# A change to a kernel

A Trainium2 kernel in raw Bass. Each change is traced through the code before it is run; then its result is given, and at the end why.

## The inputs

The reference program's inputs, by name, type and shape:

~~~text
x: float32 [1, 256, 256]
ctx_1024: float32 [1, 4096, 256]
fside_BxSxS2_0: float32 [1, 256, 4096]
mask_BxSxS2_ik1: int32 [1, 256, 4096]
mask_Bx1xS2_bf1: bool [1, 1, 4096]
L0_xattn_wq_k: float32 [256, 256]
L0_xattn_wq_b: float32 [256]
L0_xattn_wk_k: float32 [256, 256]
L0_xattn_wk_b: float32 [256]
L0_xattn_wv_k: float32 [256, 256]
L0_xattn_wv_b: float32 [256]
L0_xattn_wo_k: float32 [256, 256]
L0_xattn_wo_b: float32 [256]
L0_attn_Wq: float32 [256, 256]
L0_attn_Wk: float32 [256, 256]
L0_attn_Wv: float32 [256, 256]
L0_attn_Wo: float32 [256, 256]
L0_ffn_router_w: float32 [256, 8]
L0_ffn_router_b: float32 [8]
L0_ffn_expert_w: float32 [8, 256, 256]
L0_ffn_expert_b: float32 [8, 256]
L1_xattn_wq_kernel: float32 [256, 256]
L1_xattn_wq_bias: float32 [256]
L1_xattn_wk_kernel: float32 [256, 256]
L1_xattn_wk_bias: float32 [256]
L1_xattn_wv_kernel: float32 [256, 256]
L1_xattn_wv_bias: float32 [256]
L1_xattn_wo_kernel: float32 [256, 256]
L1_xattn_wo_bias: float32 [256]
L1_attn_g: float32 [1, 1, 256]
L1_attn_b: float32 [1, 1, 256]
L1_attn_w_qkv: float32 [256, 3072]
L1_attn_w_out: float32 [1024, 256]
L1_attn_b_out: float32 [256]
L1_ffn_Wg: float32 [8, 256]
L1_ffn_W1: float32 [8, 512, 256]
L1_ffn_W2: float32 [8, 256, 512]
L1_ffn_W3: float32 [8, 512, 256]
L2_xattn_Wk: float32 [256, 256]
L2_xattn_bk: float32 [256]
L2_xattn_Wv: float32 [256, 256]
L2_xattn_bv: float32 [256]
L2_xattn_Wq: float32 [256, 256]
L2_xattn_bq: float32 [256]
L2_xattn_Wo: float32 [256, 256]
L2_xattn_bo: float32 [256]
L2_attn_W1: float32 [256, 256]
L2_attn_b1: float32 [256]
L2_attn_W2: float32 [256, 256]
L2_attn_b2: float32 [256]
L2_attn_W3: float32 [256, 256]
L2_attn_b3: float32 [256]
L2_attn_W4: float32 [256, 256]
L2_attn_b4: float32 [256]
L2_ffn_Wg: float32 [8, 256, 256]
L2_ffn_Wu: float32 [8, 256, 256]
L2_ffn_Wd: float32 [8, 256, 256]
L2_ffn_Wr: float32 [256, 8]
L2_ffn_temperature: float32 [1]
L3_xattn_Wq: float32 [256, 256]
L3_xattn_bq: float32 [256]
L3_xattn_Wk: float32 [256, 256]
L3_xattn_bk: float32 [256]
L3_xattn_Wv: float32 [256, 256]
L3_xattn_bv: float32 [256]
L3_xattn_Wo: float32 [256, 256]
L3_xattn_bo: float32 [256]
L3_attn_gamma: float32 [256]
L3_attn_beta: float32 [256]
L3_attn_Wg: float32 [256, 256]
L3_attn_bg: float32 [256]
L3_attn_Wc: float32 [256, 256]
L3_attn_bc: float32 [256]
L3_ffn_w1: float32 [256, 1024]
L3_ffn_b1: float32 [1024]
L3_ffn_w2: float32 [1024, 256]
L3_ffn_b2: float32 [256]
~~~

## The kernel

This version passes the check below. Parts that the changes do not touch are left out, as marked.

~~~python
import math
from contextlib import ExitStack
import concourse.bass as bass
from concourse import mybir
F32 = mybir.dt.float32
BF16 = mybir.dt.bfloat16
I32 = mybir.dt.int32
U32 = mybir.dt.uint32
U8 = mybir.dt.uint8
ALU = mybir.AluOpType
ACT = mybir.ActivationFunctionType
AX = mybir.AxisListType
P = 128
D = 256
NT = 256
QT = NT // P
CT = D // P
KEYS = 4096
KT = KEYS // P
H = 16
HD = D // H
LAYERS = 4
CHUNK = 512
NCHUNK = KEYS // CHUNK
GROUP = 4
NGROUP = KT // GROUP
# ... lines 27 to 33 stand in the diff
E = 8
EPS = 1e-5
PARTS_BESIDE = [3, 2, 2]
PAIRS = [(k, q) for k, n in enumerate(PARTS_BESIDE) for q in range(n)]
R_MAX = 96
R_MASK = R_MAX + 3
ROW_AT = [HD * i for i in range(6)] + [R_MASK + 1]
# ... lines 41 to 44 left out
class Sems:
    def __init__(self, nc, ctx, prefix):
        self.nc, self.prefix, self.made = nc, prefix, {}
        ctx.callback(self.clear)
# ... lines 49 to 56 left out
class Chain:
    def __init__(self, eng, sem):
        self.eng, self.sem, self.n = eng, sem, 0
    def __call__(self, ins):
        self.n += 1
        ins.then_inc(self.sem, 1)
        self.eng.wait_ge(self.sem, self.n)
def wait_apart(eng, sem, value, least):
    value = value if isinstance(value, int) else eng.to_reg(value)
    eng.wait_ge(sem, least)
    eng.wait_ge(sem, value)
class Count:
    def __init__(self):
        self.n = 0
# ... lines 71 to 75 left out
def norm_dve(c, dve, S, src, dst, n=0):
    for t in range(QT):
        dve.bn_stats(c.stats[:, t, :], src[:, t, :]).then_inc(S("norm_stats"), 1)
# ... lines 79 to 82 left out
    dve.tensor_scalar(c.var[:, :], c.moments[:, :, 1], EPS, None, ALU.add).then_inc(S("norm_var"), 1)
    dve.wait_ge(S("norm_rstd"), n + 1)
    for t in range(QT):
        dve.tensor_scalar(dst[:, t, :], src[:, t, :], c.moments[:, t, 0:1], c.rstd[:, t:t + 1],
                          ALU.subtract, ALU.mult).then_inc(S("norm_done"), 1)
def norm_pool(c, pool, S, n=0):
    pool.wait_ge(S("norm_var"), n + 1)
    pool.tensor_tensor(c.rstd[:, :], c.var[:, :], c.minus_half[:, :], ALU.pow).then_inc(S("norm_rstd"), 1)
def turn_pe(c, pe, S, src, bank, name):
    for ct in range(CT):
        for t in range(QT):
            ins = pe.transpose(c.ps[:, bank, ct * NT + t * P:ct * NT + (t + 1) * P],
                               src[:, t, ct * P:(ct + 1) * P], c.ident[:, :])
    ins.then_inc(S(name), 1)
def keep_warm(c, pe, n, bank=7):
    for _ in range(n):
        pe.matmul(c.ps[:, bank, :], c.identb[:, :], c.idle[:, :], start=True, stop=True)
def by_tokens_pe(c, pe, out, srcT, w, bias, n_ct=CT):
    for t in range(QT):
        if bias is not None:
            pe.matmul(out[t], c.ones[0:1, 0:P], bias, start=True, stop=False)
        for ct in range(n_ct):
            ins = pe.matmul(out[t], srcT[:, ct, t * P:(t + 1) * P], w[:, ct, :],
                            start=(ct == 0 and bias is None), stop=(ct == n_ct - 1))
    return ins
def add_stream_dve(c, dve, S, bank):
# ... lines 109 to 308 stand in the diff
        self.kop = ctx.enter_context(c.nc.sbuf_tensor("kop", [P, UNROLL, KEYS], BF16))
        self.vraw = ctx.enter_context(c.nc.sbuf_tensor("vraw", [P, UNROLL, KT * HD], F32))
        self.S = Sems(c.nc, ctx, "ops")
    def load_piece(self, eng, l, h, piece):
        u = h % UNROLL
        if piece < len(PAIRS):
            at = ROW_AT[piece]
# ... lines 316 to 320 left out
    def load(self, eng, l, h):
        for piece in range(len(PAIRS) + 1):
            self.load_piece(eng, l, h, piece)
    def load_first(self, eng, l):
        for h in range(UNROLL):
            self.load(eng, l, h)
    def load_q(self, eng, sem, heads):
# ... lines 328 to 333 stand in the diff
        S = Sems(nc, ctx, f"q{l}")
        sb = lambda name, shape, dt: ctx.enter_context(nc.sbuf_tensor(f"{name}_q{l}", shape, dt))
        qf = sb("qf", [P, CT * NT], F32)
        rest = sb("qrest", [P, 2, CT * NT], F32)
        qp = sb("qp", [P, 3, CT * NT], BF16)
        raw8 = sb("raw8", [1, KEYS], U8) if l == KEYED else None
        neg_row = sb("neg_row", [1, KEYS], BF16) if l == KEYED else None
        block = ctx.enter_context(nc.Block())
        @block.vector
        def _(dve):
            norm_dve(c, dve, S, c.x, c.xn)
            dve.memset(c.qop[96:P, :, :], 0.0).then_inc(S("qop_set"), 1)
            link = Chain(dve, S("q_step"))
            dve.wait_ge(S("q_scaled"), CT)
# ... lines 348 to 350 left out
            dve.tensor_tensor(qp[:, 2, :], rest[:, 0, :], qp[:, 1, :], ALU.subtract).then_inc(S("q_split"), 1)
        @block.gpsimd
        def _(pool):
            norm_pool(c, pool, S)
            if l == KEYED:
                pool.wait_ge(S("keymask_loaded"), 16)
                pool.wait_ge(S("norm_rstd"), 1)
                pool.tensor_scalar(neg_row[:, :], raw8[:, :], -1.0, -NEG, ALU.add, ALU.mult).then_inc(S("neg_made"), 1)
        @block.tensor
        def _(pe):
            keep_warm(c, pe, NORM_FILL)
            pe.wait_ge(S("norm_done"), QT)
            turn_pe(c, pe, S, c.xn, 0, "x_turned")
            pe.wait_ge(S("xT_ready"), 1)
            for mt in range(CT):
# ... lines 366 to 368 left out
                ins.then_inc(S("q_psum"), 1)
        @block.scalar
        def _(act):
            act.wait_ge(S("x_turned"), 1)
            act.activation(c.xT[:, :, :], c.ps[:, 0, :].rearrange("p (t n) -> p t n", t=CT), ACT.Copy)\
               .then_inc(S("xT_ready"), 1)
            for mt in range(CT):
                act.wait_ge(S("q_psum"), mt + 1)
                act.activation(qf[:, mt * NT:(mt + 1) * NT], c.ps[:, 1 + mt, 0:NT], ACT.Identity,
                               bias=c.bq[:, l, mt:mt + 1], scale=Q_SCALE).then_inc(S("q_scaled"), 1)
        @block.sync
        def _(sp):
            if l == KEYED:
                sp.dma_start(raw8[:, :], c.a["mask_keys"]).then_inc(S("keymask_loaded"), 16)
            sp.wait_ge(S("q_split"), 1)
            for part in range(3):
                sp.dma_start(c.qparts.rearrange("(s t e) h q -> s (e h) t q", s=3, t=CT)[part, :, :, :],
                             qp[:, part, :].rearrange("p (t q) -> p t q", t=CT)).then_inc(S("q_stored"), 16)
            sp.wait_ge(S("q_stored"), 48)
            sp.wait_ge(S("qop_set"), 1)
            c.ops.load_q(sp, c.ops.S("q_first"), slice(0, UNROLL))
            if l == KEYED:
                sp.dma_start(c.qop[R_MASK:R_MASK + 1, :, :], c.ops.kop[R_MAX:R_MAX + 1, 0, :]
                             .rearrange("o (h q) -> o h q", h=H)).then_inc(S("mask_placed"), 16)
# ... lines 393 to 397 left out
def attend(c, l, by_query, weighted, load_next=None):
    nc = c.nc
    SC = QT * NCHUNK
    W = 2 if weighted else 4
    NP = 2 * W
    AHEAD = 30 if weighted else 24
# ... lines 404 to 407 left out
    ops, kop, qop, vraw = c.ops, c.ops.kop, c.qop, c.ops.vraw
    with ExitStack() as ctx:
        S = Sems(nc, ctx, f"att{l}")
        sb = lambda name, shape, dt: ctx.enter_context(nc.sbuf_tensor(f"{name}_a{l}", shape, dt))
# ... lines 412 to 422 left out
        block = ctx.enter_context(nc.Block())
# ... lines 424 to 446 left out
        def _(pe):
            slots = Count()
            def loaded(h):
# ... lines 450 to 700 left out
        S = Sems(nc, ctx, f"o{l}")
        block = ctx.enter_context(nc.Block())
        @block.tensor
        def _(pe):
            turn_pe(c, pe, S, c.att, 0, "att_turned")
            pe.wait_ge(S("attT_ready"), 1)
            by_tokens_pe(c, pe, [c.ps[:, 1, t * D:(t + 1) * D] for t in range(QT)], c.xT, c.wo[:, :, :],
                         None).then_inc(S("out_psum"), 1)
        @block.scalar
        def _(act):
            act.wait_ge(S("att_turned"), 1)
            act.activation(c.xT[:, :, :], c.ps[:, 0, :].rearrange("p (t n) -> p t n", t=CT), ACT.Copy)\
               .then_inc(S("attT_ready"), 1)
        @block.vector
        def _(dve):
            dve.wait_ge(S("out_psum"), 1)
            add_stream_dve(c, dve, S, 1)
def turn_act(c, act, S, bank=0, n=0):
# ... lines 719 to 723 left out
def by_channels_pe(c, pe, out, w, srcT, bias=None, n_ct=CT):
    if bias is not None:
        pe.matmul(out, bias, c.ones[0:1, 0:NT], start=True, stop=False)
    for ct in range(n_ct):
        ins = pe.matmul(out, w(ct), srcT[:, ct, :], start=(ct == 0 and bias is None), stop=(ct == n_ct - 1))
# ... lines 729 to 732 left out
    def __init__(self, c, ctx):
        self.c = c
        self.S = Sems(c.nc, ctx, "taylor_w")
        sb = lambda name, shape: ctx.enter_context(c.nc.sbuf_tensor(f"t_{name}", shape, F32))
        self.wq = sb("wq", [P, CT, 4 * P])
        self.wk = sb("wk", [P, CT, 4 * P])
        self.wv = sb("wv", [P, CT, D])
        self.wo = sb("wo", [P, CT, D])
    def load(self, sp):
        for tile, name in ((self.wq, "q"), (self.wk, "k"), (self.wv, "v"), (self.wo, "o")):
            sp.dma_start(tile[:, :, :], tiles(self.c.a[f"t_w{name}"])).then_inc(self.S(name), 16)
# ... lines 744 to 747 left out
        S = Sems(nc, ctx, "taylor")
        sb = lambda name, shape, dt: ctx.enter_context(nc.sbuf_tensor(f"t_{name}", shape, dt))
        wq, wk, wv, wo = weights.wq, weights.wk, weights.wv, weights.wo
# ... lines 751 to 757 left out
        block = ctx.enter_context(nc.Block())
        @block.sync
        def _(sp):
            c.ops.load_first(sp, 1)
        @block.gpsimd
        def _(pool):
            norm_pool(c, pool, S)
            pool.memset(vop[:, :, :, HD:32], 0.0).then_inc(S("vop_zero"), 1)
            pool.wait_ge(S("vop_zero"), 1)
            pool.memset(vop[:, :, :, HD:HD + 1], 1.0).then_inc(S("vop_ones"), 1)
# ... lines 768 to 877 left out
    def __init__(self, c, ctx):
        self.c = c
        self.S = Sems(c.nc, ctx, "first_w")
        sb = lambda name, shape: ctx.enter_context(c.nc.sbuf_tensor(f"f_{name}", shape, F32))
        self.router = sb("router", [P, CT, E])
        self.router_b = sb("router_b", [P, E])
        self.bias = sb("bias", [E, D])
        self.w = sb("w", [P, E, CT, D])
    def load(self, sp):
        a = self.c.a
        sp.dma_start(self.router[:, :, :], tiles(a["f_router"])).then_inc(self.S("router"), 16)
        sp.dma_start(self.router_b[:, :], a["f_router_b"].to_broadcast((P, E))).then_inc(self.S("router_b"), 16)
        sp.dma_start(self.bias[:, :], a["f_bias"]).then_inc(self.S("bias"), 16)
        for e in range(E):
            sp.dma_start(self.w[:, e, :, :], tiles(a["f_w"][e, :, :])).then_inc(self.S(f"expert{e}"), 16)
# ... lines 893 to 896 left out
        S = Sems(nc, ctx, "first")
        sb = lambda name, shape, dt: ctx.enter_context(nc.sbuf_tensor(f"f_{name}", shape, dt))
# ... lines 899 to 909 left out
        block = ctx.enter_context(nc.Block())
        @block.gpsimd
        def _(pool):
            norm_pool(c, pool, S)
# ... lines 914 to 993 left out
def turn_scaled_act(c, act, S, gb, bank=0):
    act.wait_ge(S("turned"), 1)
    act.wait_ge(S("scales"), 16)
    for ct in range(CT):
# ... lines 998 to 1011 left out
        S = Sems(nc, ctx, "frames")
        sb = lambda name, shape, dt: ctx.enter_context(nc.sbuf_tensor(f"m_{name}", shape, dt))
# ... lines 1014 to 1020 left out
        mask = sb("mask", [P, 3 * P], F32)
# ... lines 1022 to 1030 left out
        block = ctx.enter_context(nc.Block())
        cols = [slice(0, P), slice(P, 3 * P)]
# ... lines 1033 to 1286 left out
    def __init__(self, c, ctx):
        self.c = c
        self.S = Sems(c.nc, ctx, "choose")
        sb = lambda name, shape, dt: ctx.enter_context(c.nc.sbuf_tensor(f"e_{name}", shape, dt))
        self.router = sb("router", [P, CT, E], F32)
        self.w1 = sb("w1", [P, E, CT, self.HIDDEN], F32)
    def load_group(self, sp, n, w, g, name):
        src = self.c.a[f"e_w{n}"].rearrange("e (t p) n -> p (e t) n", p=P)
# ... lines 1295 to 1303 left out
    w1, S = weights.w1, weights.S
# ... lines 1305 to 1312 left out
        sb = lambda name, shape, dt: ctx.enter_context(nc.sbuf_tensor(f"e_{name}", shape, dt))
# ... lines 1314 to 1339 left out
        block = ctx.enter_context(nc.Block())
        @block.sync
        def _(sp):
            for g in range(G):
                weights.load_group(sp, 3, w3, g, "up")
            for g in range(G):
                weights.load_group(sp, 2, w2, g, "down")
# ... lines 1347 to 1487 left out
        self.S = Sems(c.nc, ctx, "plain_w")
        sb = lambda name, shape: ctx.enter_context(c.nc.sbuf_tensor(f"s_{name}", shape, F32))
        self.w = sb("w", [P, 4, CT, D])
        self.bqk = sb("bqk", [P, 2, CT])
        self.bv = sb("bv", [P, D])
        self.bo = sb("bo", [P, D])
    def load(self, sp):
        a = self.c.a
        sp.dma_start(self.bqk[:, :, :], a["s_bqk"]).then_inc(self.S("bqk"), 16)
        sp.dma_start(self.bv[:, :], a["s_bv"].to_broadcast((P, D))).then_inc(self.S("bv"), 16)
        sp.dma_start(self.bo[:, :], a["s_bo"].to_broadcast((P, D))).then_inc(self.S("bias_loaded"), 16)
        for k in range(4):
            sp.dma_start(self.w[:, k, :, :], tiles(a["s_w"][k, :, :])).then_inc(self.S("weights"), 16)
def plain_attention(c, weights):
    nc = c.nc
    SCALE = D ** -0.5
    with ExitStack() as ctx:
        S = Sems(nc, ctx, "plain")
        sb = lambda name, shape, dt: ctx.enter_context(nc.sbuf_tensor(f"s_{name}", shape, dt))
        w = weights.w
        bq = sb("bq", [P, CT], F32)
# ... lines 1509 to 1517 left out
        block = ctx.enter_context(nc.Block())
        @block.sync
        def _(sp):
            c.ops.load_first(sp, 3)
# ... lines 1522 to 1525 left out
            pool.tensor_scalar(bq[:, :], weights.bqk[:, 0, :], SCALE, None, ALU.mult).then_inc(S("bias_scaled"), 1)
# ... lines 1527 to 1606 left out
        self.S = Sems(c.nc, ctx, "zone_w")
        sb = lambda name, shape: ctx.enter_context(c.nc.sbuf_tensor(f"z_{name}", shape, F32))
# ... lines 1609 to 1613 left out
    def load(self, sp):
        sp.dma_start(self.router[:, :, :], tiles(self.c.a["z_router"])).then_inc(self.S("router"), 16)
        sp.dma_start(self.temp[:, :], self.c.a["z_temp"].to_broadcast((P, 1))).then_inc(self.S("router"), 16)
        load_experts(self.c, sp, self.S, "z", self.w1, self.w3, self.w2)
# ... lines 1618 to 1623 left out
        S = Sems(nc, ctx, "zone")
        sb = lambda name, shape, dt: ctx.enter_context(nc.sbuf_tensor(f"z_{name}", shape, dt))
# ... lines 1626 to 1630 left out
        picked, second, share = te("picked"), te("second"), te("share")
# ... lines 1632 to 1638 left out
        block = ctx.enter_context(nc.Block())
        @block.gpsimd
        def _(pool):
            norm_pool(c, pool, S)
# ... lines 1643 to 1703 left out
class LastWeights:
# ... lines 1705 to 1707 left out
        self.S = Sems(c.nc, ctx, "last_w")
        sb = lambda name, shape: ctx.enter_context(c.nc.sbuf_tensor(name, shape, F32))
# ... lines 1710 to 1716 left out
    def load(self, sp):
        a, S = self.c.a, self.S
# ... lines 1719 to 1726 left out
def recurrence(c, weights):
    nc = c.nc
    with ExitStack() as ctx:
        S = Sems(nc, ctx, "gru")
        sb = lambda name, shape, dt: ctx.enter_context(nc.sbuf_tensor(f"r_{name}", shape, dt))
# ... lines 1732 to 1739 left out
        block = ctx.enter_context(nc.Block())
        @block.gpsimd
        def _(pool):
            pool.wait_ge(S("norm_var"), 2)
            pool.tensor_tensor(rstd[:, :, :], var[:, :, :], c.minus_half[:, :].unsqueeze(1).to_broadcast((P, 2, QT)), ALU.pow)\
                .then_inc(S("norm_rstd"), 1)
# ... lines 1746 to 1760 left out
        def _(act):
# ... lines 1762 to 1764 left out
            for ct in range(CT):
                act.activation(c.xT[:, ct, :], c.ps[:, 0, ct * NT:(ct + 1) * NT], ACT.Identity,
                               scale=weights.r_gb[:, 0, ct:ct + 1], bias=weights.r_gb[:, 1, ct:ct + 1])\
                   .then_inc(S("xT_ready"), 1)
            act.wait_ge(weights.S("gate_bias"), 16)
            for m in range(CT):
                act.wait_ge(S("z_psum"), m + 1)
                act.activation(z[:, m, :], c.ps[:, 1 + m, 0:NT], ACT.Sigmoid,
                               bias=weights.r_bias[:, 0, m:m + 1]).then_inc(S("z_ready"), 1)
# ... lines 1774 to 1808 left out
def feed_forward(c, weights):
    nc = c.nc
    HT = weights.HIDDEN // P
    with ExitStack() as ctx:
        S = Sems(nc, ctx, "ffn")
        sb = lambda name, shape, dt: ctx.enter_context(nc.sbuf_tensor(f"g_{name}", shape, dt))
# ... lines 1815 to 1817 left out
        block = ctx.enter_context(nc.Block())
        @block.gpsimd
        def _(pool):
            norm_pool(c, pool, S)
            pool.wait_ge(weights.S("b2"), 16)
            pool.wait_ge(S("norm_done"), QT)
            pool.tensor_tensor(c.x[:, :, :], c.x[:, :, :], weights.b2[:, :].unsqueeze(1).to_broadcast((P, QT, D)), ALU.add)\
                .then_inc(S("bias_added"), 1)
        @block.tensor
        def _(pe):
            keep_warm(c, pe, NORM_FILL)
            pe.wait_ge(S("norm_done"), QT)
            turn_pe(c, pe, S, c.xn, 0, "turned")
            pe.wait_ge(S("xT_ready"), 1)
# ... lines 1832 to 1841 left out
        def _(act):
            act.activation(warm[:, :], c.ones[:, 0:1], ACT.Gelu).then_inc(S("table"), 1)
# ... lines 1844 to 1850 left out
        def _(dve):
            norm_dve(c, dve, S, c.x, c.xn)
            dve.wait_ge(S("out_psum"), 1)
            dve.wait_ge(S("bias_added"), 1)
            add_stream_dve(c, dve, S, 7)
def program(nc, a, out, steps=None):
    ctx = ExitStack()
    with ctx:
        c = Core()
        c.nc, c.a = nc, a
        sb = lambda name, shape, dt: ctx.enter_context(nc.sbuf_tensor(name, shape, dt))
        c.ps = ctx.enter_context(nc.psum_tensor("ps", [P, 8, 512], F32))
        c.x = sb("x", [P, QT, D], F32)
        c.xn = sb("xn", [P, QT, D], F32)
        c.xT = sb("xT", [P, CT, NT], F32)
        c.att = sb("att", [P, QT, D], F32)
        c.bq = sb("bq", [P, LAYERS, CT], F32)
        c.bo = sb("bo", [P, D], F32)
        c.wq = sb("wq", [P, CT, D], F32)
        c.wo = sb("wo", [P, CT, D], F32)
        c.ident = sb("ident", [P, P], F32)
        c.identb = sb("identb", [P, P], BF16)
        c.fold = sb("fold", [P, 32], F32)
        c.idle = sb("idle", [P, CHUNK], BF16)
        c.ones = sb("ones", [P, NT], F32)
        c.minus_half = sb("minus_half", [P, QT], F32)
        c.tri = sb("tri", [P, 3 * P], F32)
        c.den16 = sb("den16", [P, 32], F32)
        c.count8 = sb("count8", [P, E], F32)
        c.count8_i = sb("count8_i", [P, E], I32)
        c.stats = sb("stats", [P, QT, 6], F32)
        c.moments = sb("moments", [P, QT, 2], F32)
        c.var = sb("var", [P, QT], F32)
        c.rstd = sb("rstd", [P, QT], F32)
        c.kparts = nc.dram_tensor("kparts", (LAYERS, 3, D, KEYS), BF16).ap()
# ... lines 1886 to 1905 stand in the diff
        with ExitStack() as beside:
            weights = ChosenExperts(c, beside)
            frames(c, weights.load_first)
            experts_choose(c, weights)
        with ExitStack() as beside:
            for_plain, for_zone = PlainWeights(c, beside), ZoneWeights(c, beside)
            def load_next(sp):
# ... lines 1913 to 1923 left out
def cross(c, l, by_query, weighted, load_next=None):
    with c.nc.sbuf_tensor(f"qop{l}", [P, H, NT], BF16) as c.qop:
        queries(c, l)
        attend(c, l, by_query, weighted, load_next)
    project_out(c, l)
def store(c, out):
    nc = c.nc
    with ExitStack() as ctx:
        S = Sems(nc, ctx, "end")
        block = ctx.enter_context(nc.Block())
        @block.sync
        def _(sp):
            sp.dma_start(out.rearrange("(t p) d -> p t d", p=P), c.x[:, :, :]).then_inc(S("stored"), 16)
            sp.wait_ge(S("stored"), 16)
# ... lines 1938 to 1949 left out
def lay_out(inputs, np):
    i = {k: np.asarray(v) for k, v in inputs.items()}
    stack = lambda names, turn=(): np.ascontiguousarray(
        np.stack([i[n].T if n in turn else i[n] for n in names]))
    names = {"q": ["L0_xattn_wq_k", "L1_xattn_wq_kernel", "L2_xattn_Wq", "L3_xattn_Wq"],
             "k": ["L0_xattn_wk_k", "L1_xattn_wk_kernel", "L2_xattn_Wk", "L3_xattn_Wk"],
             "v": ["L0_xattn_wv_k", "L1_xattn_wv_kernel", "L2_xattn_Wv", "L3_xattn_Wv"],
             "o": ["L0_xattn_wo_k", "L1_xattn_wo_kernel", "L2_xattn_Wo", "L3_xattn_Wo"]}
    bias = {w: [f"L0_xattn_w{w}_b", f"L1_xattn_w{w}_bias", f"L2_xattn_b{w}", f"L3_xattn_b{w}"] for w in "qkvo"}
# ... lines 1959 to 1965 stand in the diff
    out["gT"] = np.ascontiguousarray(i["fside_BxSxS2_0"][0].T)
    out["mask"] = i["mask_BxSxS2_ik1"][0]
    out["maskT"] = np.ascontiguousarray(i["mask_BxSxS2_ik1"][0].T)
    out["mask_keys"] = np.ascontiguousarray(i["mask_Bx1xS2_bf1"][0]).view(np.uint8)
    for w in "qk":
# ... lines 1971 to 1997 left out
    bq = np.stack([turned_heads(i[n]) for n in bias["q"]])
# ... lines 1999 to 2001 left out
~~~

## The check

Each version is built for the chip and then run in the instruction-level simulator with its race detector on. The run must end, and the outputs must be finite and agree with the reference within bounds. A version can fail by a data race, a semaphore race, a deadlock, NaN or inf, wrong values, a read of memory that it has not written, or a refusal by the build. The simulator fills memory that was never written with NaN and refuses most reads of bytes that still belong to an earlier tile.

## Change 1, to the kernel above

~~~diff
--- before.py
+++ after.py
@@ -27,7 +27,6 @@
 UNROLL = 4
 Q_SCALE = float(HD) ** -0.5
 KEYED = 2
-PRIMED = 1
 NORM_FILL, FOLD_FILL, TOP_FILL = 16, 6, 28
 SOFTMAX_FILL, SCAN_FILL = 12, 12
 NEG = -(2.0 ** 100)
@@ -109,200 +108,6 @@
     dve.tensor_tensor(c.x[:, :, :], c.ps[:, bank, :].rearrange("p (t d) -> p t d", t=QT), c.x[:, :, :],
                       ALU.add).then_inc(S("x_added"), 1)
     dve.wait_ge(S("x_added"), 1)
-def constants(c):
-    nc = c.nc
-    with ExitStack() as ctx:
-        S = Sems(nc, ctx, "const")
-        block = ctx.enter_context(nc.Block())
-        @block.sync
-        def _(sp):
-            sp.dma_start(c.x[:, :, :], c.a["x"].rearrange("(t p) d -> p t d", p=P)).then_inc(S("loaded"), 16)
-            sp.dma_start(c.bq[:, :, :], c.a["bq4"]).then_inc(S("bias_loaded"), 16)
-            sp.dma_start(c.wq[:, :, :], c.a["wq4"][0, :, :].rearrange("(t p) n -> p t n", p=P)).then_inc(S("loaded"), 16)
-            sp.wait_ge(S("loaded"), 32)
-        @block.vector
-        def _(dve):
-            dve.wait_ge(S("bias_loaded"), 16)
-            dve.tensor_scalar(c.bq[:, :, :], c.bq[:, :, :], Q_SCALE, None, ALU.mult).then_inc(S("bias_scaled"), 1)
-        @block.gpsimd
-        def _(pool):
-            for k, (tile, value) in enumerate([(c.ident, 0.0), (c.identb, 0.0), (c.idle, 0.0), (c.fold, 0.0), (c.ones, 1.0),
-                                               (c.minus_half, -0.5), (c.tri, 0.5), (c.den16, 0.0)]):
-                pool.memset(tile[:, :], value).then_inc(S("filled"), 1)
-            pool.wait_ge(S("filled"), 8)
-            for tile in (c.ident, c.identb):
-                pool.affine_select(out=tile[:, :], in_=tile[:, :], compare_op=ALU.not_equal, fill=1.0, base=0,
-                                   pattern=[[-1, P]], channel_multiplier=1).then_inc(S("placed"), 1)
-            for g in range(4):
-                pool.affine_select(out=c.fold[:, :], in_=c.fold[:, :], compare_op=ALU.not_equal, fill=1.0,
-                                   base=-32 * g, pattern=[[-1, 32]], channel_multiplier=1).then_inc(S("placed"), 1)
-                pool.wait_ge(S("placed"), 3 + g)
-            for at in (0, 2 * P):
-                pool.affine_select(out=c.tri[:, at:at + P], in_=c.tri[:, at:at + P], compare_op=ALU.is_ge, fill=0.0,
-                                   base=0, pattern=[[1, P]], channel_multiplier=-1).then_inc(S("placed"), 1)
-            pool.memset(c.den16[:, HD:HD + 1], 1.0).then_inc(S("placed"), 1)
-            pool.iota(c.count8_i[:, :], pattern=[[1, E]], base=0, channel_multiplier=0).then_inc(S("placed"), 1)
-            pool.wait_ge(S("placed"), 10)
-            pool.tensor_copy(c.count8[:, :], c.count8_i[:, :]).then_inc(S("placed"), 1)
-            pool.wait_ge(S("placed"), 11)
-def project_context(c):
-    nc = c.nc
-    NK = CT * NCHUNK
-    VB = 8
-    NV = KT // VB
-    PIECE = KEYS // LAYERS
-    PIECES = 2 * QT
-    with ExitStack() as ctx:
-        S = Sems(nc, ctx, "kv")
-        sb = lambda name, shape, dt: ctx.enter_context(nc.sbuf_tensor(name, shape, dt))
-        ctxT = sb("ctxT", [P, CT, KEYS], F32)
-        wk = sb("wk", [P, CT, D], F32)
-        wv = sb("wv", [P, CT, D], F32)
-        bk = sb("bk", [P, CT], F32)
-        bv = sb("bv", [P, D], F32)
-        kp = sb("kp", [P, 4, 3, CHUNK], BF16)
-        rest = sb("rest", [P, 2, CHUNK], F32)
-        vst = sb("vst", [P, 2, H, VB, HD], F32)
-        raw = sb("raw", [P, 2, PIECE], I32)
-        block = ctx.enter_context(nc.Block())
-        ctx_v = c.a["ctxT"].rearrange("(t p) k -> p t k", p=P)
-        vout = c.vals.rearrange("l p (h k e) -> l p h k e", h=H, k=KT)
-        def mask_piece(l, i):
-            raw_i = raw[:, i % 2, :]
-            if i < QT:
-                cols = bass.ds(PIECE * l, PIECE)
-                return c.a["mask"][i * P:(i + 1) * P, cols], raw_i, c.neg_q[:, i, cols]
-            n = PIECE // NT
-            tiles_k = bass.ds(QT * n * l + n * (i - QT), n)
-            return (c.a["maskT"].rearrange("(k p) q -> p k q", p=P)[:, tiles_k, :],
-                    raw_i.rearrange("p (k q) -> p k q", q=NT), c.neg_k[:, tiles_k, :])
-        @block.sync
-        def _(sp):
-            for j in range(NCHUNK):
-                sp.dma_start(ctxT[:, :, j * CHUNK:(j + 1) * CHUNK], ctx_v[:, :, j * CHUNK:(j + 1) * CHUNK])\
-                  .then_inc(S(f"ctx_loaded{j}"), 16)
-            for n in range(4):
-                sp.sem_inc(S(f"k_stored{n}"), 16)
-            for n in range(2):
-                sp.sem_inc(S(f"v_stored{n}"), 16)
-            def load_mask(l, i):
-                sp.wait_ge(S("mask_made"), PIECES * l + i + 1)
-                src, dst, _ = mask_piece(l, i)
-                sp.dma_start(dst, src).then_inc(S(f"mask_loaded{i % 2}"), 16)
-            for l in range(LAYERS):
-                for n in range(NK):
-                    if n in (NK // 2, NK // 2 + 1):
-                        load_mask(l, n - NK // 2)
-                    sp.wait_ge(S("k_split"), NK * l + n + 1 + PRIMED)
-                    sp.dma_start(c.kparts[l, :, (n // NCHUNK) * P:(n // NCHUNK + 1) * P,
-                                          (n % NCHUNK) * CHUNK:(n % NCHUNK + 1) * CHUNK]
-                                 .rearrange("s p k -> p s k"), kp[:, n % 4, :, :]).then_inc(S(f"k_stored{n % 4}"), 16)
-                    if l >= 2:
-                        for i in range(2):
-                            c.ops.load_piece(sp, 0, 2 * (l - 2) + n // (NK // 2), 2 * (n % (NK // 2)) + i)
-                for n in range(NV):
-                    sp.wait_ge(S("v_staged"), KT * l + VB * (n + 1) + PRIMED)
-                    if n < PIECES - 2:
-                        load_mask(l, n + 2)
-                    sp.dma_start(vout[l, :, :, n * VB:(n + 1) * VB, :], vst[:, n % 2, :, :, :])\
-                      .then_inc(S(f"v_stored{n % 2}"), 16)
-                g_share = slice(KT // LAYERS * l, KT // LAYERS * (l + 1))
-                sp.dma_start(c.gT[:, g_share, :], c.a["gT"].rearrange("(k p) q -> p k q", p=P)[:, g_share, :])\
-                  .then_inc(S("g_loaded"), 16)
-                if l == 1:
-                    for n in range(4):
-                        sp.wait_ge(S(f"k_stored{n}"), 16 * (NK // 4) + 16)
-                    for n in range(2):
-                        sp.wait_ge(S(f"v_stored{n}"), 16 * (NV // 2) + 16)
-                    sp.wait_ge(S("kop_ones"), 1)
-            for n in range(4):
-                sp.wait_ge(S(f"k_stored{n}"), 16 * (NK // 4) * LAYERS + 16)
-            for n in range(2):
-                sp.wait_ge(S(f"v_stored{n}"), 16 * (NV // 2) * LAYERS + 16)
-            sp.wait_ge(S("g_loaded"), 16 * LAYERS)
-        @block.tensor
-        def _(pe):
-            pe.sem_inc(S("k_psum"), PRIMED)
-            with pe.Fori(0, LAYERS) as l:
-                pe.wait_ge(S("wk_loaded"), 32 * l + 32)
-                for n in range(NK):
-                    mt, j = n // NCHUNK, n % NCHUNK
-                    if mt == 0:
-                        pe.wait_ge(S(f"ctx_loaded{j}"), 16)
-                    pe.wait_ge(S("k_rest"), NK * l + n + 1)
-                    for ct in range(CT):
-                        ins = pe.matmul(c.ps[:, n % 2, :], wk[:, ct, mt * P:(mt + 1) * P],
-                                        ctxT[:, ct, j * CHUNK:(j + 1) * CHUNK], start=(ct == 0), stop=(ct == CT - 1))
-                    ins.then_inc(S("k_psum"), 1)
-                pe.wait_ge(S("wv_loaded"), 32 * l + 32)
-                for k in range(KT):
-                    if k >= 2:
-                        pe.wait_ge(S("v_staged"), KT * l + k - 1 + PRIMED)
-                    for ct in range(CT):
-                        ins = pe.matmul(c.ps[:, 2 + k % 2, 0:D], ctxT[:, ct, k * P:(k + 1) * P], wv[:, ct, :],
-                                        start=(ct == 0), stop=(ct == CT - 1))
-                    ins.then_inc(S("v_psum"), 1)
-        @block.scalar
-        def _(act):
-            def second(l, n):
-                act.wait_ge(S("k_rest"), NK * l + n + 3)
-                act.activation(kp[:, n % 4, 1, :], rest[:, n % 2, :], ACT.Copy).then_inc(S("k_second"), 1)
-            with act.Fori(0, LAYERS) as l:
-                act.wait_ge(S("k_psum"), NK * l + PRIMED)
-                act.wait_ge(S("k_rest"), NK * l + 2)
-                act.dma_start(wk[:, :, :], c.a["wk4"][bass.ds(l, 1), :, :].rearrange("o (t p) n -> p (o t) n", p=P))\
-                   .then_inc(S("wk_loaded"), 16)
-                act.dma_start(bk[:, :], c.a["bk4"][bass.ds(l, 1), :, :].rearrange("o p t -> (o p) t"))\
-                   .then_inc(S("wk_loaded"), 16)
-                act.wait_ge(S("v_staged"), KT * l + PRIMED)
-                act.dma_start(wv[:, :, :], c.a["wv4"][bass.ds(l, 1), :, :].rearrange("o (t p) n -> p (o t) n", p=P))\
-                   .then_inc(S("wv_loaded"), 16)
-                act.dma_start(bv[:, :], c.a["bv4"][bass.ds(l, 1), :].to_broadcast((P, D))).then_inc(S("wv_loaded"), 16)
-                act.wait_ge(S("wk_loaded"), 32 * l + 32)
-                for n in range(NK):
-                    act.wait_ge(S("k_psum"), NK * l + n + 1 + PRIMED)
-                    act.wait_ge(S(f"k_stored{n % 4}"), 16 * (NK // 4) * l + 16 * (n // 4) + 16)
-                    act.activation(kp[:, n % 4, 0, :], c.ps[:, n % 2, :], ACT.Identity,
-                                   bias=bk[:, n // NCHUNK:n // NCHUNK + 1]).then_inc(S("k_first"), 1)
-                    if n > 0:
-                        second(l, n - 1)
-                second(l, NK - 1)
-        @block.vector
-        def _(dve):
-            dve.sem_inc(S("k_rest"), 2)
-            dve.sem_inc(S("v_staged"), PRIMED)
-            dve.sem_inc(S("mask_made"), 2)
-            with dve.Fori(0, LAYERS) as l:
-                dve.wait_ge(S("wk_loaded"), 32 * l + 32)
-                for n in range(NK):
-                    dve.wait_ge(S("k_first"), NK * l + n + 1)
-                    dve.wait_ge(S("k_split"), NK * l + max(n - 1, 0) + PRIMED)
-                    dve.scalar_tensor_tensor(out=rest[:, n % 2, :], in0=c.ps[:, n % 2, :],
-                                             scalar=bk[:, n // NCHUNK:n // NCHUNK + 1], in1=kp[:, n % 4, 0, :],
-                                             op0=ALU.add, op1=ALU.subtract).then_inc(S("k_rest"), 1)
-                dve.wait_ge(S("wv_loaded"), 32 * l + 32)
-                for k in range(KT):
-                    dve.wait_ge(S("v_psum"), KT * l + k + 1)
-                    if k % VB == 0:
-                        dve.wait_ge(S(f"v_stored{(k // VB) % 2}"), 16 * (NV // 2) * l + 16 * (k // VB // 2) + 16)
-                    dve.tensor_tensor(vst[:, (k // VB) % 2, :, k % VB, :],
-                                      c.ps[:, 2 + k % 2, 0:D].rearrange("p (h e) -> p h e", h=H),
-                                      bv[:, :].rearrange("p (h e) -> p h e", h=H), ALU.add).then_inc(S("v_staged"), 1)
-                    if k % VB == VB - 1:
-                        i = k // VB
-                        dve.wait_ge(S(f"mask_loaded{i % 2}"), 16 * (PIECES // 2) * l + 16 * (i // 2 + 1))
-                        _, src, dst = mask_piece(l, i)
-                        dve.tensor_scalar(dst, src, -1.0, -NEG, ALU.add, ALU.mult).then_inc(S("mask_made"), 1)
-        @block.gpsimd
-        def _(pool):
-            pool.sem_inc(S("k_split"), PRIMED)
-            pool.memset(c.ops.kop[96:P, :, :], 1.0).then_inc(S("kop_ones"), 1)
-            pool.wait_ge(S("kop_ones"), 1)
-            with pool.Fori(0, LAYERS) as l:
-                for n in range(NK):
-                    pool.wait_ge(S("k_second"), NK * l + n + 1)
-                    pool.tensor_tensor(kp[:, n % 4, 2, :], rest[:, n % 2, :], kp[:, n % 4, 1, :], ALU.subtract)\
-                        .then_inc(S("k_split"), 1)
 class Operands:
     def __init__(self, c, ctx):
         self.c = c
@@ -328,6 +133,283 @@
         for rows, at in Q_BESIDE:
             eng.dma_start(self.c.qop[at:at + rows.stop - rows.start, heads, :], self.c.qparts[rows, heads, :])\
                .then_inc(sem, 16)
+class QueryParts:
+    def __init__(self, c, l, qf, rest, qp):
+        self.c, self.l, self.qf, self.rest, self.qp = c, l, qf, rest, qp
+    def project(self, pe, S, banks):
+        c = self.c
+        for mt in range(CT):
+            for ct in range(CT):
+                ins = pe.matmul(c.ps[:, banks[mt], 0:NT], c.wq[:, ct, mt * P:(mt + 1) * P], c.xT[:, ct, :],
+                                start=(ct == 0), stop=(ct == CT - 1))
+            ins.then_inc(S("q_psum"), 1)
+    def scale(self, act, S, banks):
+        c = self.c
+        for mt in range(CT):
+            act.wait_ge(S("q_psum"), mt + 1)
+            act.activation(self.qf[:, mt * NT:(mt + 1) * NT], c.ps[:, banks[mt], 0:NT], ACT.Identity,
+                           bias=c.bq[:, self.l, mt:mt + 1], scale=Q_SCALE).then_inc(S("q_scaled"), 1)
+    def split(self, dve, S):
+        link = Chain(dve, S("q_step"))
+        qf, rest, qp = self.qf, self.rest, self.qp
+        dve.wait_ge(S("q_scaled"), CT)
+        link(dve.tensor_copy(qp[:, 0, :], qf[:, :]))
+        link(dve.tensor_tensor(rest[:, :], qf[:, :], qp[:, 0, :], ALU.subtract))
+        link(dve.tensor_copy(qp[:, 1, :], rest[:, :]))
+        dve.tensor_tensor(qp[:, 2, :], rest[:, :], qp[:, 1, :], ALU.subtract).then_inc(S("q_split"), 1)
+    def store(self, sp, S):
+        sp.wait_ge(S("q_split"), 1)
+        for part in range(3):
+            sp.dma_start(self.c.qparts.rearrange("(s t e) h q -> s (e h) t q", s=3, t=CT)[part, :, :, :],
+                         self.qp[:, part, :].rearrange("p (t q) -> p t q", t=CT)).then_inc(S("q_stored"), 16)
+    def load(self, sp, S):
+        sp.wait_ge(S("q_stored"), 48)
+        self.c.ops.load_q(sp, self.c.ops.S("q_first"), slice(0, UNROLL))
+        self.c.ops.load_q(sp, self.c.ops.S("q_rest"), slice(UNROLL, H))
+def project_context(c):
+    nc = c.nc
+    NK = CT * NCHUNK
+    VB = 8
+    NV = KT // VB
+    PIECE = KEYS // LAYERS
+    PIECES = 2 * QT
+    SLOTS, RESTS = 5, 2
+    EARLY = 4
+    K_BANKS, V_BANKS = (0, 1, 4, 5), (2, 3, 6, 7)
+    X_BANK, Q_BANKS = 2, (3, 6)
+    units = [(l, n) for l in range(LAYERS) for n in range(NK)]
+    stored_by = lambda slot, u: 16 * len([i for i in range(u) if i % SLOTS == slot])
+    with ExitStack() as ctx:
+        S = Sems(nc, ctx, "kv")
+        sb = lambda name, shape, dt: ctx.enter_context(nc.sbuf_tensor(name, shape, dt))
+        ctxT = sb("ctxT", [P, CT, KEYS], F32)
+        wk = sb("wk", [P, CT, D], F32)
+        wv = sb("wv", [P, CT, D], F32)
+        bk = sb("bk", [P, LAYERS, CT], F32)
+        bv = sb("bv", [P, 2, D], F32)
+        kp = sb("kp", [P, SLOTS, 3, CHUNK], BF16)
+        rest = sb("rest", [P, RESTS, CHUNK], F32)
+        vst = sb("vst", [P, 2, H, VB, HD], F32)
+        raw = sb("raw", [P, PIECE], I32)
+        q = QueryParts(c, 0, c.gT[:, KT - 4:KT - 2, :].rearrange("p k q -> p (k q)"),
+                       c.gT[:, KT - 2:KT, :].rearrange("p k q -> p (k q)"),
+                       c.neg_k[:, KT - 6:KT, :].rearrange("p (s t) q -> p s (t q)", s=3))
+        block = ctx.enter_context(nc.Block())
+        ctx_v = c.a["ctxT"].rearrange("(t p) k -> p t k", p=P)
+        vout = c.vals.rearrange("l p (h k e) -> l p h k e", h=H, k=KT)
+        def mask_piece(l, i):
+            raw_i = raw[:, :]
+            if i < QT:
+                cols = slice(PIECE * l, PIECE * (l + 1))
+                return c.a["mask"][i * P:(i + 1) * P, cols], raw_i, c.neg_q[:, i, cols]
+            n = PIECE // NT
+            first = QT * n * l + n * (i - QT)
+            tiles_k = slice(first, first + n)
+            return (c.a["maskT"].rearrange("(k p) q -> p k q", p=P)[:, tiles_k, :],
+                    raw_i.rearrange("p (k q) -> p k q", q=NT), c.neg_k[:, tiles_k, :])
+        @block.sync
+        def _(sp):
+            def load_ctx(j):
+                sp.dma_start(ctxT[:, :, j * CHUNK:(j + 1) * CHUNK], ctx_v[:, :, j * CHUNK:(j + 1) * CHUNK])\
+                  .then_inc(S(f"ctx_loaded{j}"), 16)
+            load_ctx(0)
+            sp.dma_start(c.x[:, :, :], c.a["x"].rearrange("(t p) d -> p t d", p=P)).then_inc(S("x_loaded"), 16)
+            sp.dma_start(c.bq[:, :, :], c.a["bq4"]).then_inc(S("bias_loaded"), 16)
+            sp.dma_start(c.wq[:, :, :], c.a["wq4"][0, :, :].rearrange("(t p) n -> p t n", p=P)).then_inc(S("wq_loaded"), 16)
+            for j in range(1, NCHUNK):
+                load_ctx(j)
+            for l in range(LAYERS):
+                for n in range(NK):
+                    u = NK * l + n
+                    sp.wait_ge(S("k_split"), u + 1)
+                    sp.dma_start(c.kparts[l, :, (n // NCHUNK) * P:(n // NCHUNK + 1) * P,
+                                          (n % NCHUNK) * CHUNK:(n % NCHUNK + 1) * CHUNK]
+                                 .rearrange("s p k -> p s k"), kp[:, u % SLOTS, :, :]).then_inc(S(f"k_stored{u % SLOTS}"), 16)
+                    if u == EARLY:
+                        q.store(sp, S)
+                    if u == 2 * EARLY:
+                        sp.wait_ge(S("qop_set"), 1)
+                        q.load(sp, S)
+                    if l >= 2:
+                        for i in range(2):
+                            c.ops.load_piece(sp, 0, 2 * (l - 2) + n // (NK // 2), 2 * (n % (NK // 2)) + i)
+                for n in range(NV):
+                    b = NV * l + n
+                    sp.wait_ge(S("v_staged"), KT * l + VB * (n + 1))
+                    sp.dma_start(vout[l, :, :, n * VB:(n + 1) * VB, :], vst[:, b % 2, :, :, :])\
+                      .then_inc(S(f"v_stored{b % 2}"), 16)
+                if l == 1:
+                    for slot in range(SLOTS):
+                        sp.wait_ge(S(f"k_stored{slot}"), stored_by(slot, NK))
+                    for i in range(2):
+                        sp.wait_ge(S(f"v_stored{i}"), 16 * (NV // 2))
+                    sp.wait_ge(S("kop_ones"), UNROLL)
+            for slot in range(SLOTS):
+                sp.wait_ge(S(f"k_stored{slot}"), stored_by(slot, NK * LAYERS))
+            for i in range(2):
+                sp.wait_ge(S(f"v_stored{i}"), 16 * (NV // 2) * LAYERS)
+            sp.wait_ge(S("g_loaded"), 16 * LAYERS)
+        @block.tensor
+        def _(pe):
+            def key_unit(l, n):
+                u, mt, j = NK * l + n, n // NCHUNK, n % NCHUNK
+                if n == 0:
+                    pe.wait_ge(S("wk_loaded"), 16 * (l + 1))
+                if l == 0 and mt == 0:
+                    pe.wait_ge(S(f"ctx_loaded{j}"), 16)
+                if u >= 4:
+                    pe.wait_ge(S("k_rest"), u - 3)
+                for ct in range(CT):
+                    ins = pe.matmul(c.ps[:, K_BANKS[u % 4], :], wk[:, ct, mt * P:(mt + 1) * P],
+                                    ctxT[:, ct, j * CHUNK:(j + 1) * CHUNK], start=(ct == 0), stop=(ct == CT - 1))
+                ins.then_inc(S("k_psum"), 1)
+            def value_unit(l, k):
+                v = KT * l + k
+                if k == 0:
+                    pe.wait_ge(S("wv_loaded"), 16 * (l + 1))
+                if v >= 4:
+                    pe.wait_ge(S("v_staged"), v - 3)
+                for ct in range(CT):
+                    ins = pe.matmul(c.ps[:, V_BANKS[v % 4], 0:D], ctxT[:, ct, k * P:(k + 1) * P], wv[:, ct, :],
+                                    start=(ct == 0), stop=(ct == CT - 1))
+                ins.then_inc(S("v_psum"), 1)
+            for l in range(LAYERS):
+                for n in range(NK):
+                    if NK * l + n == EARLY:
+                        pe.wait_ge(S("filled"), 2)
+                        pe.wait_ge(S("placed"), 2)
+                        pe.wait_ge(S("norm_done"), QT)
+                        turn_pe(c, pe, S, c.xn, X_BANK, "x_turned")
+                        pe.wait_ge(S("xT_ready"), 1)
+                        pe.wait_ge(S("wq_loaded"), 16)
+                        q.project(pe, S, Q_BANKS)
+                    key_unit(l, n)
+                if l == 0:
+                    pe.wait_ge(S("q_scaled"), CT)
+                for k in range(KT):
+                    value_unit(l, k)
+        @block.scalar
+        def _(act):
+            def load_wk(l):
+                act.dma_start(wk[:, :, :], c.a["wk4"][l, :, :].rearrange("(t p) n -> p t n", p=P))\
+                   .then_inc(S("wk_loaded"), 16)
+            def first(u):
+                l, n = units[u]
+                act.wait_ge(S("k_psum"), u + 1)
+                if u >= SLOTS:
+                    act.wait_ge(S(f"k_stored{u % SLOTS}"), 16 * (u // SLOTS))
+                act.activation(kp[:, u % SLOTS, 0, :], c.ps[:, K_BANKS[u % 4], :], ACT.Identity,
+                               bias=bk[:, l, n // NCHUNK:n // NCHUNK + 1]).then_inc(S("k_first"), 1)
+            def second(u):
+                act.wait_ge(S("k_rest"), u + 1)
+                act.activation(kp[:, u % SLOTS, 1, :], rest[:, u % RESTS, :], ACT.Copy).then_inc(S("k_second"), 1)
+            load_wk(0)
+            act.dma_start(bk[:, :, :], c.a["bk4"]).then_inc(S("bk_loaded"), 16)
+            act.wait_ge(S("bk_loaded"), 16)
+            for u, (l, n) in enumerate(units):
+                if u == EARLY:
+                    act.wait_ge(S("x_turned"), 1)
+                    act.activation(c.xT[:, :, :], c.ps[:, X_BANK, :].rearrange("p (t n) -> p t n", t=CT), ACT.Copy)\
+                       .then_inc(S("xT_ready"), 1)
+                    act.wait_ge(S("bias_scaled"), 1)
+                    q.scale(act, S, Q_BANKS)
+                if n == 2:
+                    if l > 0:
+                        act.wait_ge(S("v_psum"), KT * l)
+                    if l > 1:
+                        act.wait_ge(S("v_staged"), KT * (l - 1))
+                    act.dma_start(wv[:, :, :], c.a["wv4"][l, :, :].rearrange("(t p) n -> p t n", p=P))\
+                       .then_inc(S("wv_loaded"), 16)
+                    act.dma_start(bv[:, l % 2, :], c.a["bv4"][l:l + 1, :].to_broadcast((P, D))).then_inc(S("bv_loaded"), 16)
+                first(u)
+                if n > 0:
+                    second(u - 1)
+                if n == NK - 1:
+                    second(u)
+                    if l + 1 < LAYERS:
+                        load_wk(l + 1)
+                    for i in range(PIECES):
+                        piece = PIECES * l + i
+                        if piece >= 1:
+                            act.wait_ge(S("mask_made"), piece)
+                        src, dst, _ = mask_piece(l, i)
+                        act.dma_start(dst, src).then_inc(S("mask_loaded"), 16)
+                        if i == 0:
+                            g_share = slice(KT // LAYERS * l, KT // LAYERS * (l + 1))
+                            act.dma_start(c.gT[:, g_share, :], c.a["gT"].rearrange("(k p) q -> p k q", p=P)[:, g_share, :])\
+                               .then_inc(S("g_loaded"), 16)
+        @block.vector
+        def _(dve):
+            dve.memset(c.qop[96:P, :, :], 0.0).then_inc(S("qop_set"), 1)
+            dve.wait_ge(S("bias_loaded"), 16)
+            dve.tensor_scalar(c.bq[:, :, :], c.bq[:, :, :], Q_SCALE, None, ALU.mult).then_inc(S("bias_scaled"), 1)
+            dve.wait_ge(S("x_loaded"), 16)
+            norm_dve(c, dve, S, c.x, c.xn)
+            dve.wait_ge(S("bk_loaded"), 16)
+            for l in range(LAYERS):
+                for n in range(NK):
+                    u = NK * l + n
+                    if u == EARLY:
+                        q.split(dve, S)
+                    dve.wait_ge(S("k_first"), u + 1)
+                    if u >= RESTS:
+                        dve.wait_ge(S("k_split"), u - RESTS + 1)
+                    dve.scalar_tensor_tensor(out=rest[:, u % RESTS, :], in0=c.ps[:, K_BANKS[u % 4], :],
+                                             scalar=bk[:, l, n // NCHUNK:n // NCHUNK + 1], in1=kp[:, u % SLOTS, 0, :],
+                                             op0=ALU.add, op1=ALU.subtract).then_inc(S("k_rest"), 1)
+                dve.wait_ge(S("bv_loaded"), 16 * (l + 1))
+                for k in range(KT):
+                    v, b = KT * l + k, NV * l + k // VB
+                    dve.wait_ge(S("v_psum"), v + 1)
+                    if k % VB == 0 and b >= 2:
+                        dve.wait_ge(S(f"v_stored{b % 2}"), 16 * (b // 2))
+                    dve.tensor_tensor(vst[:, b % 2, :, k % VB, :],
+                                      c.ps[:, V_BANKS[v % 4], 0:D].rearrange("p (h e) -> p h e", h=H),
+                                      bv[:, l % 2, :].rearrange("p (h e) -> p h e", h=H), ALU.add).then_inc(S("v_staged"), 1)
+                    if k % VB == VB - 1:
+                        i = k // VB
+                        dve.wait_ge(S("mask_loaded"), 16 * (PIECES * l + i + 1))
+                        _, src, dst = mask_piece(l, i)
+                        dve.tensor_scalar(dst, src, -1.0, -NEG, ALU.add, ALU.mult).then_inc(S("mask_made"), 1)
+        @block.gpsimd
+        def _(pool):
+            pool.memset(c.minus_half[:, :], -0.5).then_inc(S("half_filled"), 1)
+            for tile in (c.ident, c.identb):
+                pool.memset(tile[:, :], 0.0).then_inc(S("filled"), 1)
+            pool.wait_ge(S("filled"), 2)
+            for tile in (c.ident, c.identb):
+                pool.affine_select(out=tile[:, :], in_=tile[:, :], compare_op=ALU.not_equal, fill=1.0, base=0,
+                                   pattern=[[-1, P]], channel_multiplier=1).then_inc(S("placed"), 1)
+            pool.wait_ge(S("half_filled"), 1)
+            norm_pool(c, pool, S)
+            def third(u):
+                pool.wait_ge(S("k_second"), u + 1)
+                pool.tensor_tensor(kp[:, u % SLOTS, 2, :], rest[:, u % RESTS, :], kp[:, u % SLOTS, 1, :], ALU.subtract)\
+                    .then_inc(S("k_split"), 1)
+            for l in range(LAYERS):
+                for n in range(NK):
+                    third(NK * l + n)
+                if l == 0:
+                    fill_constants(c, pool, S)
+                    for u in range(UNROLL):
+                        pool.memset(c.ops.kop[96:P, u, :], 1.0).then_inc(S("kop_ones"), 1)
+                    pool.wait_ge(S("kop_ones"), UNROLL)
+def fill_constants(c, pool, S):
+    for tile, value in ((c.idle, 0.0), (c.fold, 0.0), (c.ones, 1.0), (c.tri, 0.5), (c.den16, 0.0)):
+        pool.memset(tile[:, :], value).then_inc(S("later_filled"), 1)
+    pool.wait_ge(S("later_filled"), 5)
+    for g in range(4):
+        pool.affine_select(out=c.fold[:, :], in_=c.fold[:, :], compare_op=ALU.not_equal, fill=1.0,
+                           base=-32 * g, pattern=[[-1, 32]], channel_multiplier=1).then_inc(S("later_placed"), 1)
+        pool.wait_ge(S("later_placed"), g + 1)
+    for at in (0, 2 * P):
+        pool.affine_select(out=c.tri[:, at:at + P], in_=c.tri[:, at:at + P], compare_op=ALU.is_ge, fill=0.0,
+                           base=0, pattern=[[1, P]], channel_multiplier=-1).then_inc(S("later_placed"), 1)
+    pool.memset(c.den16[:, HD:HD + 1], 1.0).then_inc(S("later_placed"), 1)
+    pool.iota(c.count8_i[:, :], pattern=[[1, E]], base=0, channel_multiplier=0).then_inc(S("later_placed"), 1)
+    pool.wait_ge(S("later_placed"), 8)
+    pool.tensor_copy(c.count8[:, :], c.count8_i[:, :]).then_inc(S("later_placed"), 1)
+    pool.wait_ge(S("later_placed"), 9)
 def queries(c, l):
     nc = c.nc
     with ExitStack() as ctx:
@@ -1886,20 +1968,20 @@
         c.qparts = nc.dram_tensor("qparts", (3 * HD, H, NT), BF16).ap()
         c.vals = nc.dram_tensor("vals", (LAYERS, P, KT * D), F32).ap()
         c.ops = Operands(c, ctx)
-        constants(c)
         steps = 12 if steps is None else steps
         with ExitStack() as masks:
             sb = lambda name, shape, dt: masks.enter_context(nc.sbuf_tensor(name, shape, dt))
             c.neg_q = sb("neg_q", [P, QT, KEYS], BF16)
             c.neg_k = sb("neg_k", [P, KT, NT], BF16)
-            with nc.sbuf_tensor("gT", [P, KT, NT], F32) as c.gT:
+            with nc.sbuf_tensor("gT", [P, KT, NT], F32) as c.gT, nc.sbuf_tensor("qop0", [P, H, NT], BF16) as c.qop:
                 project_context(c)
                 with ExitStack() as beside:
                     for_taylor, for_expert = TaylorWeights(c, beside), FirstExpertWeights(c, beside)
                     def load_next(sp):
                         for_taylor.load(sp)
                         for_expert.load(sp)
-                    cross(c, 0, True, True, load_next)
+                    attend(c, 0, True, True, load_next)
+                    project_out(c, 0)
                     taylor(c, for_taylor)
                     first_expert(c, for_expert)
             cross(c, 1, True, False)
@@ -1959,7 +2041,7 @@
     out = {f"w{w}4": stack(n, turn=n[2:]) for w, n in names.items()}
     turned_heads = lambda a: np.ascontiguousarray(a.reshape(*a.shape[:-1], H, HD).swapaxes(-1, -2).reshape(a.shape))
     out["wq4"] = turned_heads(out["wq4"])
-    out["bk4"] = np.ascontiguousarray(stack(bias["k"]).reshape(LAYERS, CT, P).transpose(0, 2, 1))
+    out["bk4"] = np.ascontiguousarray(stack(bias["k"]).reshape(LAYERS, CT, P).transpose(2, 0, 1))
     out["bv4"] = stack(bias["v"])
     out["x"] = i["x"][0]
     out["ctxT"] = np.ascontiguousarray(i["ctx_1024"][0].T)
~~~

### Trace

1. Hunks in order.
- `PRIMED` goes.
- `constants` and the old `project_context` go.
- `QueryParts` arrives, putting `qf` and `rest` in `gT` and `qp` in `neg_k`.
- The new `project_context` has five `kp` slots, two `rest` slots, K banks (0,1,4,5), V banks (2,3,6,7), X bank 2, Q banks (3,6), one `raw`, and Python loops.
- `fill_constants` arrives on Pool.
- `program` keeps `qop0` beside `gT` and calls `attend` and `project_out` directly.
- `bk4` changes its transpose.

2. Does `bk` get the right layout? `reshape(LAYERS, CT, P).transpose(2, 0, 1)` gives [128,4,2], and `bk` is `[P, LAYERS, CT]`. The reads `bk[:, l, n // NCHUNK]` name layer and half. ACT and DVE both wait `bk_loaded` 16. Correct.

3. Space during the projection, in bytes per partition. Core tensors: x, xn, xT, att 8192; bq 32; bo 1024; wq and wo 4096; ident 512; identb 256; fold 128; idle and ones 2048; minus_half 8; tri 1536; den16 128; count tiles 64; stats, moments, var, rstd 80. Sum 18104. Operands: kop 32768 and vraw 8192, giving 59064. neg_q and neg_k 32768: 91832. gT 32768: 124600. qop 8192: 132792. ctxT 32768: 165560. wk, wv 4096: 169656. bk 32, bv 2048: 171736. kp 5*3*512*2 = 15360: 187096. rest 4096: 191192. vst 16384: 207576. raw 4096: 211672. The Trainium skill's SBUF page leaves about 208 KiB, so about 1,200 bytes remain. Rounding the few odd sizes (8, 16, 48) up to 32 costs under 200 bytes. It fits, narrowly.

4. `qop0` now also lives through `taylor` and `first_expert`. Base 132792 plus Taylor weights 12288 plus expert weights 17504 is 162584, leaving about 50 KB for locals whose lines are partly left out. No total can be formed; growth is 8 KiB.

5. K pipeline, first trips. PE runs units 0 to 3 without a rest wait. ACT `first(0)`, then `first(1)`, `second(0)`. DVE u=2 waits `k_split` 1, and Pool's `third(0)` needs `k_second` 1, already issued. DVE u=3 waits 2, from `second(1)` at ACT u=2. At u=4 PE waits `norm_done` 2, turns into bank 2; ACT copies, PE projects into banks 3 and 6, ACT scales, DVE splits. PE `key_unit(4)` then waits `k_rest` 1, long met. DVE u=4 needs `k_split` 3, whose `second(2)` ran at ACT u=3. No cycle: the norm comes before DVE's K loop and before Pool's thirds.

6. Can slot reuse overwrite a store? `first(5)` writes slot 0 after `k_stored0` >= 16; u=20 waits 64, which is units 0, 5, 10, 15. Thus one DMA per slot semaphore is in flight, as the DMA page's warning about shared semaphores demands. `rest[u % 2]` is rewritten at `k_split` >= u-1, so `third(u-2)` has ended, and with it `second(u-2)`. At u=63: slot 3, wait 16*12, units 3 to 58. Right.

7. SP order. At u=4 it waits `k_split` 5, needing `second(4)` after `first(5)`, which needs only the store of unit 0. It issues the slot 4 store before `q.store` blocks on `q_split`. At u=8 it needs `k_split` 9, so `first(9)`, so `k_stored4` 16 from that store. Closed. Then `q_stored` 48 is the full total of three DMAs, and `qop_set` covers the memset of rows 96 and up before `load_q`.

8. Banks. K unit u reuses the bank of u-4 after `k_rest` >= u-3, and DVE's read there follows ACT's by `k_first`. V unit v waits `v_staged` >= v-3. Before v=0, bank 2 was freed through `xT_ready`, banks 3 and 6 through `pe.wait_ge(S("q_scaled"), CT)`. K and V banks are disjoint, so no bank has two engines at once.

9. Weights. `load_wk(l + 1)` follows `second(u)` of the last unit, so every K matmul has ended. `wv` reload waits `v_psum` 32*l. `bv` slot l%2 waits `v_staged` 32*(l-1), the last reader of layer l-2. For l=1, `v_psum` 32 implies DVE passed `bv_loaded` 16 already, since PE's v=31 needed `v_staged` 28; increments of two `bv` loads never mix.

10. Masks with one `raw`. Piece p is issued after `mask_made` >= p, and DVE waits 16*(p+1). In layer 0 ACT holds until DVE has done k=23 for piece 3; PE and DVE need nothing from ACT during values. ACT then goes on to layer 1. No deadlock.

11. The suspicious aliases: `qf` is gT tiles 28..29, `rest` 30..31, `qp` neg_k tiles 26..31. gT share l=3 is tiles 24..31, issued after `mask_made` 12; DVE's split preceded by far, and the chain `q_split`, `q_stored`, later `k_stored` also reaches ACT. neg_k tiles 24..31 are written only at l=3, i=2 and 3; masks of l=2 end at tile 23. DMA reads of `qp` ended at SP's `q_stored` 48 wait, and DVE's `v_stored` waits for b >= 2 depend on SP DMAs issued after it. Ordered. Shapes: 2*256 = 512 and 6*256 = 3*512 match.

12. SP at the end of layer 1 waits `stored_by(slot, 16)`: 64 for slot 0, 48 for the others; V waits 32 each, which is b=0..3. Layer 0's kparts and vals are landed before `load_piece`, and `kop_ones` 4 covers the memsets. The inner lines of `load_piece` are left out, its arguments unchanged.

13. Constants. Pool writes `minus_half` then waits `half_filled` before the `pow`. `ident` waits `filled` 2, and PE waits `placed` 2. In `fill_constants`, 4 folds, 2 tri, 1 den16, 1 iota make 8 before the wait of 8; the copy makes 9. `ones`, `idle`, `fold` have no reader in this block outside `fill_constants`. `bq` is scaled before `q.scale` through `bias_scaled`.

14. After the block, `attend(0)` needs `q_first` and `q_rest`, both fed by `q.load` on the persistent `c.ops.S`. The waits inside `attend` are left out; `queries(0)` loaded through the same `load_q`. `project_out` reads `c.att` as before. Clearing the "kv" semaphores finds every DMA waited, x, bq, wq, K, V, g, masks among them.

15. Weighing: no fault was met. The riskiest new access is DVE and DMA reuse of gT and neg_k tiles for the query parts, closed by `sp.wait_ge(S("q_stored"), 48)` together with the `v_stored` and `mask_made` waits. The remaining danger is space, about 1,200 bytes short of the limit, and the unseen locals of `taylor`. The forecast is a pass.

Verdict before the run: it passes the check (chance of passing: 83 in 100).

### Result

The version passed the check. It also gave the right result on a Trainium2 chip.

## Why change 1 passed

A near version deadlocked:

~~~text
DeadlockException: Deadlock detected!
simulate(): machine quiescent with 55 timeline(s) still parked — deadlock:
  core 0 I-108: parked on SemWait { wait: SyncWait { sync_type: semaphore, id: 111, ant_name: Some("kv_k_split"), wait_mode: sem_ge_imm, wait_value: Some(16), wait_reg: None }, receive_overhead_ns: 0 }
  core 0 I-1373: parked on SemWait { wait: SyncWait { sync_type: semaphore, id: 123, ant_name: Some("kv_v_stored0"), wait_mode: sem_ge_imm, wait_value: Some(16), wait_reg: None }, receive_overhead_ns: 7 }
[cut]
~~~

From that version to this one:

~~~diff
--- before.py
+++ after.py
@@ -323,11 +323,10 @@
                     act.dma_start(bv[:, l % 2, :], c.a["bv4"][l:l + 1, :].to_broadcast((P, D))).then_inc(S("bv_loaded"), 16)
                 first(u)
-                if u > 0:
+                if n > 0:
                     second(u - 1)
                 if n == NK - 1:
+                    second(u)
                     if l + 1 < LAYERS:
                         load_wk(l + 1)
-                    else:
-                        second(u)
                     for i in range(PIECES):
                         piece = PIECES * l + i
~~~

The easiest place to break is the layer boundary on ACT. At `n == NK - 1` ACT runs `act.wait_ge(S("mask_made"), piece)` for each piece from 1 on, three times in layer 0 and four in each later layer, and these waits hold it until DVE has progressed through the values.

In layer 0, piece 3 needs `mask_made` 3, which DVE gives after k=23. DVE must first pass k=16 (b=2), where it waits `v_stored0` 16. SP issues that store only after its K loop, whose last wait is `k_split` 16. Pool's `third(15)` gives that value, and it waits `k_second` 16 from ACT's `second(15)`. The unconditional `second(u)` before the mask loop keeps this order.

The near version called `second(u)` there only in the last layer. Elsewhere the last unit's second part came from `if u > 0` after the next layer's first unit (`first(16)` for layer 0), behind the mask waits. The message shows two links of that ring: a wait on `kv_k_split` for 16 and one on `kv_v_stored0` for 16. ACT at `mask_made` 3 and Pool at `k_second` 16 are likely the other links; the printed part cuts off.

The rule comes from the code: an engine's later instruction cannot feed a wait that its own earlier wait depends on. The simulator and the chip run both passed this version.

The trace in hindsight. No single step decided it. Step 10 looked at the right waits but closed them with a false reason: "PE and DVE need nothing from ACT during values". DVE waits `mask_loaded`, fed by ACT's DMAs, and at k=16 waits `v_stored0` 16, which reaches back through `k_split` 16 to ACT's `second(15)`. Step 9 cites `second(u)` of the last unit only for the `wk` reload.

The space sum recounts to 211672 of about 212,800 bytes, and the pass settles it with the doubt over `taylor`'s unseen locals in step 4. Steps 4, 12 and 14 lean on left-out lines.

To carry over. When waits for another engine's progress are added at a loop boundary of a software-pipelined engine, follow that progress through stores and slot reuse back to the engine, and check that its delayed last stage is issued before the waits.
